# A change to a kernel

A Trainium2 kernel in raw Bass. Each change is traced through the code before it is run; then its result is given, and at the end why.

## The inputs

The reference program's inputs, by name, type and shape:

~~~text
x: float32 [8, 256, 256]
ctx_512: float32 [8, 1601, 64]
L0_xattn_Wq: float32 [2048, 256]
L0_xattn_w_kc_q: float32 [16, 128, 192]
L0_xattn_w_kc_kv: float32 [16, 128, 64]
L0_xattn_W_qr: float32 [16, 192, 64]
L0_xattn_W_kr: float32 [16, 64, 64]
L0_xattn_Wo: float32 [256, 2048]
L0_ffn_W_r: float32 [256, 1]
L0_ffn_b_r: float32 [1]
L0_ffn_W1: float32 [256, 1024]
L0_ffn_b1: float32 [1024]
L0_ffn_W2: float32 [1024, 256]
L0_ffn_b2: float32 [256]
L0_ffn_position_ids: int32 [4, 512]
L0_ffn_cache_position: int32 [512]
L1_xattn_Wq: float32 [256, 256]
L1_xattn_Wkv_expand: float32 [512, 64]
L1_xattn_Wout: float32 [256, 256]
L1_ffn_Wg: float32 [256, 8]
L1_ffn_W1: float32 [8, 256, 352]
L1_ffn_W3: float32 [8, 256, 352]
L1_ffn_W2: float32 [8, 352, 256]
L1_ffn_sw1: float32 [256, 352]
L1_ffn_sw3: float32 [256, 352]
L1_ffn_sw2: float32 [352, 256]
~~~

## The kernel

This version passes the check below. Parts that the changes do not touch are left out, as marked.

~~~python
from contextlib import ExitStack
import numpy as np
import concourse.bass as bass
from concourse import mybir
ALU = mybir.AluOpType
ACT = mybir.ActivationFunctionType
F32 = mybir.dt.float32
F16 = mybir.dt.float16
BF16 = mybir.dt.bfloat16
U32 = mybir.dt.uint32
AX = mybir.AxisListType
P = 128
BF_NP = mybir.dt.np(BF16)
B, S, D = 8, 256, 256
L = 1601
ST = S // P
NT = B * ST
DK = D // P
H0, K0, DC, DCQ, R0 = 16, 128, 64, 192, 64
LT = -(-L // P)
# ... lines 21 to 27 stand in the diff
SHIFT_ROWS = 16
SHIFT_MUL = 1.0 / (SHIFT_ONE * SHIFT_ROWS)
LN_1024 = float(np.log(1024.0))
LIVE = []
def new_semaphore(nc, name):
    LIVE.append(nc.alloc_semaphore(name))
    return LIVE[-1]
# ... lines 35 to 46 left out
def rstd_refined(nc, link, rstd, root, agg, tmp):
# ... lines 48 to 51 left out
    link(nc.vector.tensor_scalar(tmp, tmp, -0.5, 1.5, ALU.mult, ALU.add))
    link(nc.vector.tensor_tensor(rstd, rstd, tmp, ALU.mult))
def phase_weights(nc, ctx, t, keep):
    def sb(name, shape, dt=F32):
        return ctx.enter_context(nc.sbuf_tensor(name, shape, dt))
    def sem(name):
        return new_semaphore(nc, name)
# ... lines 59 to 65 stand in the diff
    wo = sb("a_wo", [P, DK, H0 * K0])
    x = sb("a_x", [P, NT, D])
# ... lines 68 to 77 stand in the diff
    kv = keep["kv"]
    junk = sb("a_junk", [P, DK * DCQ])
# ... lines 80 to 82 left out
    w_scale = sb("a_w_scale", [P, H0])
    m_scale = sb("a_m_scale", [P, H0])
# ... lines 85 to 99 left out
    chain = sem("a_chain")
# ... lines 101 to 107 stand in the diff
                                                  sem("kv_turned"), sem("roped"))
# ... lines 109 to 115 left out
    with nc.Block() as block:
        @block.sync
        def _(sp):
# ... lines 119 to 136 left out
            sp.dma_start(wo[:], t["L0_xattn_Wo"].rearrange("(c e) k -> e c k", e=P)).then_inc(in_o, 16)
# ... lines 138 to 155 stand in the diff
                r = rot[b % 2]
                pool.wait_ge(in_k[b], 32)
                if b >= 2:
                    pool.wait_ge(roped, b - 1)
# ... lines 160 to 166 left out
                if b < POOL_SUMS:
                    nc.gpsimd.tensor_tensor(kv[:, b], kv[:, b], r[:], ALU.add).then_inc(roped, 1)
# ... lines 169 to 238 left out
        def _(act):
# ... lines 240 to 253 left out
            for g in range(H0 // 2):
                n = A_RT + g
                act.wait_ge(a_full, n + 1)
                nc.scalar.activation(rT[:, 2 * g:2 * g + 2, :].rearrange("r h c -> r (h c)"),
                                     psA[n % 4][0:R0, :], ACT.Copy).then_inc(a_done, 1)
            for g in range(H0 // 2):
                n = A_WOT + g
                act.wait_ge(a_full, n + 1)
                nc.scalar.activation(woT[:, 2 * g:2 * g + 2, :].rearrange("k h e -> k (h e)"),
                                     psA[n % 4][:, :], ACT.Copy).then_inc(a_done, 1)
            act.wait_ge(d_done, D_M + N_M)
            for h in range(H0):
                act.wait_ge(norms_ready, H0 + h)
                nc.scalar.activation(junk[0:HALF, 0:2 * DC], m[:, h, :, :].rearrange("p e d -> p (e d)"),
                                     ACT.Square,
                                     accum_out=norms[0:HALF, H0 + h:H0 + h + 1]).then_inc(norms_ready, 1)
# ... lines 270 to 278 left out
        def _(dve):
# ... lines 280 to 293 left out
            for j in range(NT):
                nc.vector.tensor_scalar(x[:, j, :], x[:, j, :], agg[:, j, 0:1], rstd[:, j:j + 1],
                                        ALU.subtract, ALU.mult).then_inc(xln_ready, 1)
            dve.wait_ge(d_full, 1)
            nc.vector.tensor_scalar(nsum[:, 0:H0], psD[0][:, 0:H0], 1e-30, None, ALU.add).then_inc(d_done, 1)
            dve.wait_ge(d_done, 1)
            dve.sem_inc(wsum_ready, 1)
            dve.wait_ge(wnorm_ready, 1)
# ... lines 302 to 317 stand in the diff
                split_rest(2 * g + 1)
# ... lines 319 to 324 stand in the diff
                nc.vector.tensor_copy(wvo[:, 2 * g:2 * g + 2, :].rearrange("p g e -> p (g e)"),
# ... lines 326 to 331 left out
            link(nc.vector.tensor_scalar(bound[:], bound[:], 4.0 * D, 1e-30, ALU.mult, ALU.add))
            dve.sem_inc(b2_ready, 1)
            dve.wait_ge(bound_ready, 1)
            link(nc.vector.reciprocal(bound[:], bound[:]))
# ... lines 336 to 346 stand in the diff
                nc.vector.tensor_tensor(keep["xl"][:, :, 256 * g:256 * (g + 1)],
                                        psD[n % 4][:].rearrange("p (c s) -> p c s", c=DK),
                                        keep["xh"][:, :, 256 * g:256 * (g + 1)], ALU.subtract).then_inc(d_done, 1)
            for b in range(B):
                if b < POOL_SUMS:
                    dve.wait_ge(roped, b + 1)
# ... lines 353 to 358 left out
def phase_context(nc, ctx, t, keep):
    def sb(name, shape, dt=F32):
        return ctx.enter_context(nc.sbuf_tensor(name, shape, dt))
    def sem(name):
        return new_semaphore(nc, name)
# ... lines 364 to 376 left out
    with nc.Block() as block:
        @block.sync
# ... lines 379 to 386 stand in the diff
        def _(pool):
# ... lines 388 to 395 left out
        def _(dve):
# ... lines 397 to 414 left out
            for b in range(B):
                link(nc.vector.tensor_scalar(V[:, b, :, DC:2 * DC], kv[:, b], kscale[:, 0:1], None, ALU.mult))
                nc.vector.scalar_tensor_tensor(out=V[:, b, :, 0:DC], in0=kv[:, b], scalar=kscale[:, 0:1],
                                               in1=V[:, b, :, DC:2 * DC], op0=ALU.mult,
                                               op1=ALU.subtract).then_inc(v_ready, 1)
# ... lines 420 to 435 left out
        def _(act):
            act.dma_start(keep["ident16"][:], t["ident16"]).then_inc(in_ident, 16)
            for n, (b, lo, hi) in enumerate(jobs):
                w = min(hi * P, L) - lo * P
                act.wait_ge(kt_full, n + 1)
                if b % 2 == 0:
                    nc.scalar.activation(KK2[DC:P, b * L + lo * P:b * L + lo * P + w], ps[n % 8][DC:P, 0:w],
                                         ACT.Copy).then_inc(k2_done, 1)
                nc.scalar.activation(KK1[:, b * L + lo * P:b * L + lo * P + w], ps[n % 8][:, 0:w],
                                     ACT.Copy).then_inc(k1_done, 1)
def phase_attention0(nc, ctx, t, keep):
    def sb(name, shape, dt=F32):
        return ctx.enter_context(nc.sbuf_tensor(name, shape, dt))
    def sem(name):
        return new_semaphore(nc, name)
    HALF_L = 400
    TAIL = L - 3 * HALF_L
    AHEAD = 4
    V, KK1, KK2, xh, xl = keep["V"], keep["KK1"], keep["KK2"], keep["xh"], keep["xl"]
    kk1 = sb("c_kk1", [P, L], F16)
    kk2 = sb("c_kk2", [P, L], F16)
    kkm = [sb(f"c_kkm{i}", [P, TAIL], F16) for i in range(2)]
# ... lines 458 to 467 stand in the diff
    rest = [sb(f"c_rest{i}", [P, 4 * S if i < 3 else S], F16) for i in range(4)]
    mcol = sb("c_mcol", [P, ST, DC], F16)
    exp_scale = [sb(f"c_exp_scale{i}", [P, 1]) for i in range(AHEAD)]
    W = 2 * DC + 1
    acc = [sb(f"c_acc{i}", [P, ST, W]) for i in range(2)]
    psS = [ctx.enter_context(nc.psum_tensor(f"c_psS{i}", [P, 1024], F32)) for i in range(2)]
    psM = ctx.enter_context(nc.psum_tensor("c_psM", [P, 2, 512], F32))
    psQ = ctx.enter_context(nc.psum_tensor("c_psQ", [P, 512], F32))
    psV = ctx.enter_context(nc.psum_tensor("c_psV", [P, 512], F32))
# ... lines 477 to 484 stand in the diff
    s_full, exp_done = sem("s_full"), sem("exp_done")
    rest_done = sem("rest_done")
# ... lines 487 to 493 stand in the diff
    N = B * H0
    GROUPS = [(0, 4), (4, 8), (8, 12), (12, 13)]
    CHUNKS = [((0, HALF_L), (HALF_L, HALF_L)), ((L - 2 * TAIL, TAIL), (L - TAIL, TAIL))]
    def head(n):
        return n % H0
    def refill_x(queue, b):
        for i, part in enumerate((xh, xl)):
            queue.dma_start(xb[:, i], part[:, :, bass.ds(b * S, S)]).then_inc(in_xb, 16)
    def refill_maxima(queue, b, half):
        for i, (c0, w) in enumerate(CHUNKS[half]):
            queue.dma_start(kkm[half][i * DC:(i + 1) * DC, 0:w],
                            KK1[DC:P, bass.ds(b * L + c0, w)]).then_inc(in_kkm[half], 16)
    def refill_scores(queue, b, g):
        c0, c1 = GROUPS[g][0] * P, min(GROUPS[g][1] * P, L)
        for part, whole in ((kk1, KK1), (kk2, KK2)):
            queue.dma_start(part[:, c0:c1], whole[:, bass.ds(b * L + c0, c1 - c0)]).then_inc(in_kk[g], 16)
# ... lines 510 to 512 left out
                     ).then_inc(in_v[g], 16)
# ... lines 514 to 533 stand in the diff
                if b is not None and u == 3:
                    sp.wait_ge(s_full, 4 * n + 2)
                    refill_scores(sp, b, 1)
                    sp.wait_ge(s_full, 4 * n + 3)
# ... lines 538 to 547 stand in the diff
                    sp.wait_ge(pv_done, 4 * n + 6)
                    refill_values(sp, b, 1)
# ... lines 550 to 557 stand in the diff
                if b is not None and u == 3:
                    sp.wait_ge(pv_done, 4 * n + 7)
                    refill_values(sp, b, 2)
                sp.wait_ge(pv_drained, n + 2)
                sp.dma_start(t["acc_scr"][n], acc[u % 2][:]).then_inc(sent[u % 2], 16)
                if b is not None and u == 3:
                    refill_values(sp, b, 3)
# ... lines 565 to 573 stand in the diff
                sp.wait_ge(sent[u], 16 + 16 * (H0 // 2))
            sp.dma_start(keep["wvo"], t["wvo_scr"]).then_inc(keep["in_wvo"], 16)
            sp.dma_start(keep["acc0"].rearrange("p h s w -> p h (s w)"),
                         t["acc_scr"][0:H0].rearrange("h p s w -> p h (s w)")).then_inc(keep["in_acc0"], 16)
# ... lines 578 to 611 stand in the diff
                if k == 0 and not (isinstance(n, int) and n == 0):
                    pe.wait_ge(shift_done, n)
                if not (isinstance(n, int) and n == 0 and k == 0):
                    pe.wait_ge(mx_done, 4 * n + k)
                for i, (c0, w) in enumerate(CHUNKS[half]):
                    rows = slice(i * DC, (i + 1) * DC)
                    mm = pe.matmul(psM[:, i, 0:w], q1[slot][rows, st * P:(st + 1) * P],
                                   kkm[half][rows, 0:w], start=True, stop=True)
                mm.then_inc(mx_full, 1)
            def shift(n):
                for st in range(ST):
                    mm = pe.transpose(shiftT[:, st, :], mcol[:, st, :], ident16[:])
                mm.then_inc(shift_full, 1)
            def scores(n, g, slot, part=None):
                lo, hi = GROUPS[g]
                k0, k1 = part or (0, 2 * (hi - lo))
# ... lines 628 to 638 left out
            def values(n, g, part=None):
# ... lines 640 to 645 left out
                high = prob[g][:].bitcast(BF16).rearrange("p (c t) -> p c t", t=2)[:, :, 1]
                for i in range(lo + t0, lo + t1):
                    r = P if i < LT - 1 else LLAST
                    for st in range(ST):
                        c0 = (i - lo) * S + st * P
                        pe.matmul(psV[:, st * W:(st + 1) * W], high[0:r, c0:c0 + P],
                                  vb[0:r, i, :],
                                  start=(i == 0 and st == 0), stop=False, skip_group_check=True)
                        mm = pe.matmul(psV[:, st * W + DC:(st + 1) * W], rest[g][0:r, c0:c0 + P],
                                       vb[0:r, i, DC:W],
                                       start=False, stop=(i == LT - 1), skip_group_check=True)
# ... lines 657 to 682 stand in the diff
                pe.wait_ge(in_v[g], 16)
            scores(0, 0, 0)
# ... lines 685 to 690 stand in the diff
                        if i == 1:
# ... lines 692 to 700 stand in the diff
                        if i == 2:
                            maxima(n + 2, 0, s2)
                        scores(n + 1, 0, s1, (2 * i, 2 * i + 2))
# ... lines 704 to 717 stand in the diff
            def exp(n, g, slot):
# ... lines 719 to 724 left out
                nc.scalar.activation(prob[g][0:r, 0:w], psS[g % 2][0:r, 0:w], ACT.Exp, bias=keep["ln1024"][0:r, :],
                                     scale=exp_scale[slot][0:r, :]).then_inc(exp_done, 1)
# ... lines 727 to 730 left out
            act.sem_inc(exp_done, 2)
# ... lines 732 to 739 stand in the diff
                    n = AHEAD * j + u
                    exp(n, 1, u)
                    exp(n, 2, u)
# ... lines 743 to 772 stand in the diff
                dve.wait_ge(in_kkm[(k + 1) % 2], 32 * ((n + (k + 1) // 4) // H0) + 32)
                w = CHUNKS[half][0][1]
                nc.vector.tensor_reduce(mxp[:, st, half:half + 1], psM[:, :, 0:w], AX.XY,
                                        ALU.max).then_inc(mx_done, 1)
            def join(n, slot):
                dve.wait_ge(mx_done, 4 * n + 4)
                nc.vector.tensor_scalar(exp_scale[slot][:], keep["qk_scale"][:, bass.ds(head(n), 1)], 1.0, None,
                                        ALU.mult).then_inc(mx_joined, 1)
                nc.vector.tensor_reduce(mx, mxp, AX.X, ALU.max).then_inc(mx_joined, 1)
                dve.wait_ge(mx_joined, 2 * n + 2)
                if not isinstance(n, int) or n > 0:
                    dve.wait_ge(shift_full, n)
                m = mx.unsqueeze(2).broadcast_to([P, ST, SHIFT_ROWS])
                nc.vector.tensor_scalar(mcol[:, :, 0:SHIFT_ROWS], m, -SHIFT_MUL, None,
                                        ALU.mult).then_inc(mcol_done, 1)
                dve.wait_ge(mcol_done, 2 * n + 1)
# ... lines 789 to 818 stand in the diff
                lo, hi = GROUPS[g]
# ... lines 820 to 822 left out
                high = prob[g][:].bitcast(BF16).rearrange("p (c t) -> p c t", t=2)[:, :, 1]
                nc.gpsimd.tensor_tensor(rest[g][0:r, 0:w], prob[g][0:r, 0:w], high[0:r, 0:w],
                                        ALU.subtract).then_inc(rest_done, 1)
# ... lines 826 to 833 left out
def phase_project0(nc, ctx, t, keep, x):
    def sb(name, shape, dt=F32):
        return ctx.enter_context(nc.sbuf_tensor(name, shape, dt))
    def sem(name):
        return new_semaphore(nc, name)
    W = 2 * DC + 1
    G = H0 // 2
    wvo = keep["wvo"]
# ... lines 842 to 943 left out
class Norm:
    POOL_TILES = 3
    def __init__(self, nc, ctx, t, x, xn, xT, tag, banks):
        def sb(name, shape, dt=F32):
            return ctx.enter_context(nc.sbuf_tensor(tag + name, shape, dt))
        def sem(name):
            return new_semaphore(nc, tag + name)
# ... lines 951 to 1019 left out
FT = DFF // P
# ... lines 1021 to 1024 left out
def phase_ffn0(nc, ctx, t, x, xn, xT):
    def sb(name, shape, dt=F32):
        return ctx.enter_context(nc.sbuf_tensor("e_" + name, shape, dt))
    def sem(name):
        return new_semaphore(nc, "e_" + name)
# ... lines 1030 to 1039 left out
    w2 = sb("w2", [P, FT, D])
    rows = sb("rows", [P, NT * P])
# ... lines 1042 to 1046 left out
    slot = sb("slot", [P, NT])
# ... lines 1048 to 1221 left out
def phase_qkv1(nc, ctx, t, x, xn, xT, qT, kT, v, vm):
    def sb(name, shape, dt=F32):
        return ctx.enter_context(nc.sbuf_tensor("f_" + name, shape, dt))
    def sem(name):
        return new_semaphore(nc, "f_" + name)
# ... lines 1227 to 1334 left out
def phase_attention1(nc, ctx, t, x, qT, kT, v, vm):
    def sb(name, shape, dt=F32):
        return ctx.enter_context(nc.sbuf_tensor("g_" + name, shape, dt))
    def sem(name):
        return new_semaphore(nc, "g_" + name)
# ... lines 1340 to 1355 left out
    psS = [ctx.enter_context(nc.psum_tensor(f"g_psS{i}", [P, 1024], F32)) for i in range(2)]
# ... lines 1357 to 1385 left out
    with nc.Block() as block:
# ... lines 1387 to 1427 left out
        def _(pe):
            def scores(b, k, u):
                js, w, st = unit(k)
                hh = k // 3
                slot = psS[k % 2]
# ... lines 1433 to 1435 left out
                j0, step = js[0], js[1] - js[0]
                for i in range(2):
                    rows = slice(i * 64, (i + 1) * 64)
# ... lines 1439 to 1568 left out
        def _(dve):
            def maxima(b, k):
                n = UNITS * b + k
                dve.wait_ge(s_full, n + 1)
                if not isinstance(n, int) or n >= 2:
                    dve.wait_ge(exp_done, n)
                nh = len(heads(k))
                nc.vector.tensor_reduce(bias[k % 2][:, 0:nh], psS[k % 2][:].rearrange("p (h k) -> p h k", h=nh),
                                        AX.X, ALU.max, negate=True).then_inc(bias_ready, 1)
# ... lines 1578 to 1595 left out
            def add(b):
                dve.wait_ge(p_full, b + 1)
                rows = x[:, bass.ds(b * ST, ST), :]
# ... lines 1599 to 1632 left out
def phase_moe(nc, ctx, t, x, xn, xT):
    def sb(name, shape, dt=F32):
        return ctx.enter_context(nc.sbuf_tensor("m_" + name, shape, dt))
    def sem(name):
        return new_semaphore(nc, "m_" + name)
    FTN = len(FT1)
# ... lines 1639 to 1649 left out
    w2 = [sb(f"w2_{i}", [P, FTN, D]) for i in range(2)]
# ... lines 1651 to 1668 left out
    slot = sb("slot", [P, NT])
# ... lines 1670 to 1673 left out
    psH = [ctx.enter_context(nc.psum_tensor(f"m_psH{i}", [P, 512], F32)) for i in range(4)]
# ... lines 1675 to 1678 left out
    zeroed, chain, const = sem("zeroed"), sem("chain"), sem("const")
# ... lines 1680 to 1685 left out
    stored = [sem(f"stored{i}") for i in range(2)]
# ... lines 1687 to 1697 left out
    with nc.Block() as block:
        @block.sync
        def _(sp):
# ... lines 1701 to 1711 left out
            def weights(e, u):
# ... lines 1713 to 1763 left out
        def _(pe):
            def hidden(n, a1, a3, moving, part):
                for f in ((0,), (1, 2))[part]:
                    f0, fw = FT1[f]
                    slot = psH[f]
# ... lines 1769 to 1799 left out
            def own(e, j, u, last):
# ... lines 1801 to 1839 left out
        def _(act):
# ... lines 1841 to 1853 left out
            def own(e, u, last=None):
# ... lines 1855 to 1879 left out
        def _(dve):
# ... lines 1881 to 1936 left out
            nc.vector.tensor_copy(s_idx[:], slot[:]).then_inc(idx_ready, 1)
# ... lines 1938 to 1947 left out
            def add_own(j0, j1):
                for j in range(j0, j1):
                    nc.vector.scalar_tensor_tensor(out=x[:, j, :], in0=back[:, j, :], scalar=gate[:, j:j + 1],
                                                   in1=x[:, j, :], op0=ALU.mult, op1=ALU.add).then_inc(x_final, 1)
# ... lines 1952 to 1959 left out
            add_shared(n, i)
# ... lines 1961 to 1968 stand in the diff
    "oe_scr": (E1 * CAP1, D),
}
def tables():
    def rope(length, dim):
        e = np.arange(0, dim, 2, dtype=np.float32) / np.float32(dim)
        inv = (np.float32(1.0) / np.power(10000.0, e.astype(np.float64)).astype(np.float32)).astype(np.float32)
        f = (np.arange(length, dtype=np.float32)[:, None] * inv[None, :]).astype(np.float64)
        return (np.repeat(np.sin(f), 2, axis=1).astype(np.float32),
                np.repeat(np.cos(f), 2, axis=1).astype(np.float32))
# ... lines 1978 to 1986 stand in the diff
        full = np.zeros((LT * P, DC), np.float32)
        full[:L] = tab
        tabs[name] = full.reshape(LT, P, DC).transpose(1, 0, 2)
    tabs["ident"] = np.eye(P, dtype=np.float32)
    tabs["upper"] = np.triu(np.ones((P, P), np.float32)).astype(BF_NP)
    tabs["iota"] = np.broadcast_to(np.arange(P, dtype=np.float32), (P, P))
# ... lines 1993 to 2001 left out
def build(nc, t):
    LIVE.clear()
    with ExitStack() as whole:
        def sb(ctx, name, shape, dt=F32):
            return ctx.enter_context(nc.sbuf_tensor(name, shape, dt))
# ... lines 2007 to 2010 left out
        wvo = kv[:, n_acc:n_acc + H0 // 2 * D].rearrange("p (g d) -> p g d", g=H0 // 2)
        layer0 = whole.enter_context(ExitStack())
        keep = {
            "qscale": sb(layer0, "qscale", [P, H0]),
            "qk_scale": sb(layer0, "qk_scale", [P, H0]),
            "k_unscale": k_unscale,
            "acc0": acc0,
# ... lines 2018 to 2024 stand in the diff
            "kv": kv.rearrange("p (b t d) -> p b t d", b=B, t=LT),
            "xh": sb(layer0, "xh", [P, DK, B * S], F16),
            "xl": sb(layer0, "xl", [P, DK, B * S], F16),
# ... lines 2028 to 2037 stand in the diff
        keep["KK2"] = sb(layer0, "KK2", [P, B * L], F16)
# ... lines 2039 to 2042 left out
        layer0.close()
# ... lines 2044 to 2083 left out
~~~

## The check

Each version is built for the chip and then run in the instruction-level simulator with its race detector on. The run must end, and the outputs must be finite and agree with the reference within bounds. A version can fail by a data race, a semaphore race, a deadlock, NaN or inf, wrong values, a read of memory that it has not written, or a refusal by the build. The simulator fills memory that was never written with NaN and refuses most reads of bytes that still belong to an earlier tile.

## Change 1, to the kernel above

~~~diff
--- before.py
+++ after.py
@@ -21,7 +21,9 @@
 LLAST = L - (LT - 1) * P
 HALF = DCQ // 2
 EPS = 1e-5
-W2_PAD = 16
+NP0 = H0 // 2
+PQ = 3 * P
+REM = HALF - (P - HALF)
 QK_TOP = 2.0 ** 14
 W_TOP = 2.0 ** 12
 SHIFT_ONE = 2.0 ** 15
@@ -59,7 +61,9 @@
     wqk = sb("a_wqk", [P, H0 * (D + DCQ)])
     wq = wqk[:, 0:H0 * D].rearrange("p (h d) -> p h d", h=H0)
     wkcq = wqk[:, H0 * D:H0 * (D + DCQ)].rearrange("p (h q) -> p h q", h=H0)
-    w2p = wqk[:, 0:H0 * DK * DCQ].bitcast(F16).rearrange("p (h t q) -> p h t q", h=H0, t=2)
+    w2p = wqk[:, 0:H0 * DK * DCQ].bitcast(F16).rearrange("p (g q) -> p g q", g=NP0)
+    wA = w2p[:, :, 0:8 * P].rearrange("p g (t a k) -> p g t a k", t=2, k=P)
+    wR = w2p[:, :, 8 * P:12 * P].rearrange("p g (t a k) -> p g t a k", t=2, k=REM)
     wqr = sb("a_wqr", [HALF, H0, 2, R0])
     wkr = sb("a_wkr", [DC, H0, R0])
     wkckv = sb("a_wkckv", [P, H0, DC])
@@ -68,10 +72,9 @@
     w2 = sb("a_w2", [P, H0, DK * DCQ])
     rT = sb("a_rT", [R0, H0, DCQ + DC])
     m = sb("a_m", [HALF, H0, 2, DC])
-    m2 = w2[0:HALF].rearrange("p h q -> p (h q)")[:, 0:H0 * 4 * DC].rearrange("p (h a b d) -> p h a b d",
-                                                                            h=H0, a=2, b=2)
     woT = sb("a_woT", [P, H0, D])
     wvo = sb("a_wvo", [P, H0 // 2, D])
+    mzero = wvo[:].rearrange("p g d -> p (g d)")[:, 0:PQ]
     rot = [sb(f"a_rot{i}", [P, LT, DC]) for i in range(2)]
     cosk = sb("a_cosk", [P, LT, DC])
     sink = sb("a_sink", [P, LT, DC])
@@ -101,7 +104,8 @@
     consts, agg_done = sem("a_consts"), sem("a_agg_done")
     var_ready, root_ready, xln_ready = sem("var_ready"), sem("root_ready"), sem("xln_ready")
     norms_ready, b2_ready, bound_ready = sem("norms_ready"), sem("b2_ready"), sem("bound_ready")
-    m2_ready, stored = sem("m2_ready"), sem("a_stored")
+    m_scaled, stored = sem("m_scaled"), sem("a_stored")
+    mzero_ready, m_cleared = sem("mzero_ready"), sem("m_cleared")
     wsum_ready, wnorm_ready, w2p_done, xh_done = (sem("wsum_ready"), sem("wnorm_ready"), sem("w2p_done"),
                                                   sem("xh_done"))
     in_t, kv_zeroed, rotated, kv_turned, roped = (sem("in_t"), sem("kv_zeroed"), sem("rotated"),
@@ -138,18 +142,30 @@
             sp.dma_start(wkckv[:], t["L0_xattn_w_kc_kv"].rearrange("h k d -> k h d")).then_inc(in_o, 16)
             for b in range(1, B):
                 load_context(b)
-            sp.wait_ge(w2p_done, 2 * H0)
-            sp.dma_start(t["w2_scr"].rearrange("h p c -> p h c"),
-                         wqk[:, 0:H0 * DK * DCQ].rearrange("p (h c) -> p h c", h=H0)).then_inc(stored, 16)
+            sp.wait_ge(mzero_ready, 1)
+            sp.dma_start(t["m_scr"].rearrange("g p c -> p g c"),
+                         mzero.unsqueeze(1).broadcast_to([P, NP0, PQ])).then_inc(m_cleared, 16)
+            sp.wait_ge(w2p_done, 3 * H0)
+            sp.dma_start(t["w2_scr"].rearrange("g p c -> p g c"),
+                         wqk[:, 0:H0 * DK * DCQ].rearrange("p (g c) -> p g c", g=NP0)).then_inc(stored, 16)
             sp.wait_ge(d_done, D_NM)
             sp.dma_start(t["wvo_scr"], wvo[:]).then_inc(stored, 16)
-            sp.wait_ge(m2_ready, 2)
-            sp.dma_start(t["m_scr"].rearrange("h p c -> p h c"),
-                         m2.rearrange("p h a b d -> p h (a b d)")).then_inc(stored, 16)
-            sp.wait_ge(stored, 48)
+            sp.wait_ge(m_cleared, 16)
+            sp.wait_ge(m_scaled, 1)
+            mp = m[:].rearrange("p (g u) e d -> p g u e d", u=2)
+            for e in range(2):
+                c0 = e * P
+                sp.dma_start(t["m_scr"][:, 0:HALF, c0:c0 + DC].rearrange("g p d -> p g d"),
+                             mp[:, :, 0, e, :]).then_inc(stored, 16)
+                sp.dma_start(t["m_scr"][:, HALF:P, c0 + DC:c0 + 2 * DC].rearrange("g p d -> p g d"),
+                             mp[0:P - HALF, :, 1, e, :]).then_inc(stored, 16)
+                sp.dma_start(t["m_scr"][:, e * REM:(e + 1) * REM, 2 * P + DC:PQ].rearrange("g p d -> p g d"),
+                             mp[P - HALF:HALF, :, 1, e, :]).then_inc(stored, 16)
+            sp.wait_ge(stored, 16 * 8)
         @block.gpsimd
         def _(pool):
             nc.gpsimd.memset(kv[:, :, LT - 1, :], 0.0).then_inc(kv_zeroed, 1)
+            nc.gpsimd.memset(mzero, 0.0).then_inc(mzero_ready, 1)
             pool.wait_ge(in_t, 32)
             h = DC // 2
             for b in range(B):
@@ -302,16 +318,22 @@
             link(nc.vector.reciprocal(w_scale[:], w_norm[:]))
             link(nc.vector.tensor_scalar(w_scale[:], w_scale[:], W_TOP, None, ALU.mult))
             dve.wait_ge(a_done, H0)
+            def pieces(h, part):
+                g, rows = h // 2, w2[:, h, :].rearrange("p (a k) -> p a k", k=HALF)
+                if h % 2 == 0:
+                    return [(wA[:, g, part, :, 0:HALF], rows)]
+                return [(wA[:, g, part, :, HALF:P], rows[:, :, 0:P - HALF]),
+                        (wR[:, g, part, :, :], rows[:, :, P - HALF:HALF])]
             def split(h):
-                nc.vector.tensor_scalar(w2p[:, h, 0, :], w2[:, h, :], w_scale[:, h:h + 1], None,
-                                        ALU.mult).then_inc(w2p_done, 1)
+                for out, rows in pieces(h, 0):
+                    nc.vector.tensor_scalar(out, rows, w_scale[:, h:h + 1], None, ALU.mult).then_inc(w2p_done, 1)
             def split_rest(h):
-                dve.wait_ge(w2p_done, H0 + h)
-                nc.vector.scalar_tensor_tensor(out=w2p[:, h, 1, :], in0=w2[:, h, :], scalar=w_scale[:, h:h + 1],
-                                               in1=w2p[:, h, 0, :], op0=ALU.mult,
-                                               op1=ALU.subtract).then_inc(w2p_done, 1)
+                for (out, rows), (high, _) in zip(pieces(h, 1), pieces(h, 0)):
+                    nc.vector.scalar_tensor_tensor(out=out, in0=rows, scalar=w_scale[:, h:h + 1], in1=high,
+                                                   op0=ALU.mult, op1=ALU.subtract).then_inc(w2p_done, 1)
             for h in range(H0):
                 split(h)
+            dve.wait_ge(w2p_done, 3 * NP0)
             for g in range(N_M):
                 n = D_M + g
                 split_rest(2 * g)
@@ -319,6 +341,7 @@
                 dve.wait_ge(d_full, n + 1)
                 nc.vector.tensor_copy(m[:, 2 * g:2 * g + 2, :, :].rearrange("p h e d -> p (h e d)"),
                                       psD[n % 4][0:HALF, 0:4 * DC]).then_inc(d_done, 1)
+            dve.wait_ge(m_cleared, 16)
             for g in range(N_VO):
                 n = D_VO + g
                 dve.wait_ge(d_full, n + 1)
@@ -336,11 +359,9 @@
             link(nc.vector.tensor_scalar(keep["qscale"][:], bound[:], QK_TOP, None, ALU.mult))
             link(nc.vector.tensor_tensor(m_scale[:], keep["qscale"][:], w_norm[:], ALU.mult))
             link(nc.vector.tensor_scalar(m_scale[:], m_scale[:], 1.0 / W_TOP, None, ALU.mult))
-            for k in range(2):
-                nc.vector.tensor_tensor(
-                    m2[:, :, :, k, :], m[:],
-                    m_scale[0:HALF, :].unsqueeze(2).unsqueeze(3).broadcast_to([HALF, H0, 2, DC]),
-                    ALU.mult).then_inc(m2_ready, 1)
+            nc.vector.tensor_tensor(
+                m[:], m[:], m_scale[0:HALF, :].unsqueeze(2).unsqueeze(3).broadcast_to([HALF, H0, 2, DC]),
+                ALU.mult).then_inc(m_scaled, 1)
             for g in range(N_XT):
                 n = D_XT + g
                 dve.wait_ge(xh_done, g + 1)
@@ -379,8 +400,9 @@
         def _(sp):
             for i, part in enumerate((keep["xh"], keep["xl"])):
                 sp.dma_start(keep["xb"][:, i], part[:, :, 0:S]).then_inc(keep["in_xb"], 16)
-            sp.dma_start(keep["w2s"][:, 0:DK * DCQ], t["w2_scr"][0]).then_inc(keep["in_w2"], 16)
-            sp.dma_start(keep["ms"][:], t["m_scr"][0].rearrange("p (a b) -> p a b", a=2)).then_inc(keep["in_m"], 16)
+            sp.dma_start(keep["w2s"][:, 0:4 * P], t["w2_scr"][0, :, 0:4 * P]).then_inc(keep["in_wA"], 16)
+            sp.dma_start(keep["w2s"][:, 4 * P:6 * P], t["w2_scr"][0, :, 4 * P:6 * P]).then_inc(keep["in_wR"], 16)
+            sp.dma_start(keep["ms"][:], t["m_scr"][0].rearrange("p (a b) -> p a b", a=3)).then_inc(keep["in_m"], 16)
             sp.dma_start(keep["tabA"][:], t["tabA"]).then_inc(keep["in_tab"], 16)
             sp.dma_start(keep["tabB"][:], t["tabB"]).then_inc(keep["in_tab"], 16)
         @block.gpsimd
@@ -458,10 +480,11 @@
     vb = sb("c_vb", [P, LT, 2 * DC + 1], F16)
     ident16 = keep["ident16"]
     tabA, tabB, w2s, ms, xb = (keep[name] for name in ("tabA", "tabB", "w2s", "ms", "xb"))
-    in_tab, in_w2, in_m, in_xb = (keep[name] for name in ("in_tab", "in_w2", "in_m", "in_xb"))
-    w2p = w2s[:].bitcast(F16)
-    ropeB = sb("c_ropeB", [HALF, 2, S])
-    roped = sb("c_roped", [HALF, 2, S])
+    in_tab, in_wA, in_wR, in_m, in_xb = (keep[name] for name in ("in_tab", "in_wA", "in_wR", "in_m", "in_xb"))
+    wA = w2s[:, 0:4 * P].bitcast(F16).rearrange("p (t c e k) -> p t c e k", t=2, c=DK, e=2)
+    wR = w2s[:, 4 * P:6 * P].bitcast(F16).rearrange("p (t c k) -> p t c k", t=2, c=DK)
+    ropeB = sb("c_ropeB", [P, 3, S])
+    roped = sb("c_roped", [P, 3, S])
     q1 = [sb(f"c_q1_{i}", [P, S], F16) for i in range(AHEAD)]
     q2 = [sb(f"c_q2_{i}", [P, S], F16) for i in range(AHEAD)]
     prob = [sb(f"c_prob{i}", [P, 4 * S if i < 3 else S]) for i in range(4)]
@@ -477,8 +500,9 @@
     mxp = psM[:, 0, HALF_L + DC + 4:HALF_L + DC + 4 + 2 * ST].rearrange("p (s h) -> p s h", s=ST)
     mx = psM[:, 0, HALF_L + DC + 4 + 2 * ST:HALF_L + DC + 4 + 3 * ST]
     shiftT = psM[0:DC, :, HALF_L:HALF_L + DC].bitcast(F16)
-    qb_full, rope_done, qk_full = sem("qb_full"), sem("rope_done"), sem("qk_full")
-    rope_added = sem("rope_added")
+    qA_full, qR_full, qk_full = sem("qA_full"), sem("qR_full"), sem("qk_full")
+    turnA, turnR = sem("turnA"), sem("turnR")
+    ropedA, ropedR = sem("ropedA"), sem("ropedR")
     qh_done, ql_done = sem("qh_done"), sem("ql_done")
     mx_full, mx_done, mx_joined, mcol_done = sem("mx_full"), sem("mx_done"), sem("mx_joined"), sem("mcol_done")
     shift_full, shift_done = sem("shift_full"), sem("shift_done")
@@ -487,7 +511,7 @@
     pv_done = sem("pv_done")
     pv_drained = sem("pv_drained")
     sent = [sem(f"sent{i}") for i in range(2)]
-    zeroed, pad_zeroed = sem("c_zeroed"), sem("pad_zeroed")
+    zeroed = sem("c_zeroed")
     in_kk = [sem(f"in_kk{g}") for g in range(4)]
     in_v = [sem(f"in_v{g}") for g in range(4)]
     in_kkm = [sem(f"in_kkm{i}") for i in range(2)]
@@ -514,20 +538,27 @@
     with nc.Block() as block:
         @block.sync
         def _(sp):
-            def load_w2(n):
-                sp.dma_start(w2s[:, 0:DK * DCQ], t["w2_scr"][head(n)]).then_inc(in_w2, 16)
-            def load_m(n):
-                sp.dma_start(ms[:], t["m_scr"][head(n)].rearrange("p (a b) -> p a b", a=2)).then_inc(in_m, 16)
+            def load_wA(p):
+                sp.dma_start(w2s[:, 0:4 * P], t["w2_scr"][p % NP0, :, 0:4 * P]).then_inc(in_wA, 16)
+            def load_wR(p):
+                sp.dma_start(w2s[:, 4 * P:6 * P], t["w2_scr"][p % NP0, :, 4 * P:6 * P]).then_inc(in_wR, 16)
+            def load_m(p):
+                sp.dma_start(ms[:], t["m_scr"][p % NP0].rearrange("p (a b) -> p a b", a=3)).then_inc(in_m, 16)
             for half in range(2):
                 refill_maxima(sp, 0, half)
-            for n in range(AHEAD - 1):
-                sp.wait_ge(qb_full, n + 1)
-                load_w2(n + 1)
-                sp.wait_ge(qk_full, n + 1)
-                load_m(n + 1)
+            for p in range(2):
+                sp.wait_ge(qA_full, p + 1)
+                load_wA(p + 1)
+                sp.wait_ge(qR_full, p + 1)
+                load_wR(p + 1)
+                sp.wait_ge(qk_full, p + 1)
+                load_m(p + 1)
             sp.sem_inc(sent[0], 16)
             sp.sem_inc(sent[1], 16)
-            def step(n, u, b=None):
+            def step(n, p, u, b=None):
+                if b is not None and u == 0:
+                    sp.wait_ge(qR_full, p)
+                    refill_x(sp, b)
                 if b is not None and u == 2:
                     sp.wait_ge(mx_full, 4 * (n + 1) + 4)
                     refill_maxima(sp, b, 1)
@@ -538,10 +569,12 @@
                     refill_scores(sp, b, 2)
                     sp.wait_ge(pv_done, 4 * n + 5)
                     refill_values(sp, b, 0)
-                sp.wait_ge(qb_full, n + 4)
-                if b is not None and u == 0:
-                    refill_x(sp, b)
-                load_w2(n + 4)
+                if u % 2 == 0:
+                    sp.wait_ge(qA_full, p + 1)
+                    load_wA(p + 1)
+                else:
+                    sp.wait_ge(qR_full, p + 1)
+                    load_wR(p + 1)
                 if b is not None and u == 3:
                     sp.wait_ge(s_full, 4 * n + 4)
                     refill_scores(sp, b, 3)
@@ -550,8 +583,9 @@
                 if b is not None and u == 2:
                     sp.wait_ge(s_full, 4 * (n + 1) + 1)
                     refill_scores(sp, b, 0)
-                sp.wait_ge(qk_full, n + 4)
-                load_m(n + 4)
+                if u % 2 == 1:
+                    sp.wait_ge(qk_full, p + 1)
+                    load_m(p + 1)
                 if b is not None and u == 1:
                     sp.wait_ge(mx_full, 4 * (n + 2) + 3)
                     refill_maxima(sp, b, 0)
@@ -565,9 +599,9 @@
             def batch_steps(b, following):
                 with sp.Fori(0, H0 // AHEAD - 1) as j:
                     for u in range(AHEAD):
-                        step(b * H0 + j * AHEAD + u, u)
+                        step(b * H0 + j * AHEAD + u, b * NP0 + j * (AHEAD // 2) + (AHEAD + u) // 2, u)
                 for u in range(AHEAD):
-                    step(b * H0 + (H0 - AHEAD + u), u, following)
+                    step(b * H0 + (H0 - AHEAD + u), b * NP0 + (H0 + u) // 2, u, following)
             with sp.Fori(0, B - 1) as b:
                 batch_steps(b, b + 1)
             for u in range(2):
@@ -578,34 +612,41 @@
             batch_steps(B - 1, 0)
             for u in range(2):
                 sp.wait_ge(sent[u], 16 + 16 * (N // 2))
-            sp.wait_ge(in_w2, 16 * (N + 4))
+            sp.wait_ge(in_wA, 16 * (N // 2 + 3))
+            sp.wait_ge(in_wR, 16 * (N // 2 + 3))
             for g in range(4):
                 sp.wait_ge(in_kk[g], 32 * (B + 1))
                 sp.wait_ge(in_v[g], 16 * (B + 1))
             for half in range(2):
                 sp.wait_ge(in_kkm[half], 32 * (B + 1))
             sp.wait_ge(in_xb, 32 * (B + 1))
-            sp.wait_ge(in_m, 16 * (N + 4))
+            sp.wait_ge(in_m, 16 * (N // 2 + 3))
         @block.tensor
         def _(pe):
-            def q_big(n, e, maxima_of=None):
-                if e == 0:
-                    pe.wait_ge(in_w2, 16 * (n + 1))
+            def q_rows(out, weights, maxima_of):
                 for c in range(DK):
-                    c0 = c * DCQ + e * HALF
                     for i, (w, x) in enumerate(((0, 0), (0, 1), (1, 0))):
                         if maxima_of is not None and c == DK - 1 and i == 2:
                             pe.wait_ge(mcol_done, 2 * maxima_of + 2)
-                        mm = pe.matmul(psQ[:, e * S:(e + 1) * S],
-                                       w2p[:, w * DK * DCQ + c0:w * DK * DCQ + c0 + P], xb[:, x, c, :],
+                        mm = pe.matmul(out, weights[:, w, c], xb[:, x, c, :],
                                        start=(c == 0 and i == 0), stop=(c == DK - 1 and i == 2))
-                if e == 1:
-                    mm.then_inc(qb_full, 1)
-            def q_lat(n):
-                pe.wait_ge(rope_added, n + 1)
-                pe.wait_ge(in_m, 16 * (n + 1))
-                for e in range(2):
-                    mm = pe.matmul(psQ[:, 0:S], ms[:, e, :], roped[:, e, :], start=(e == 0), stop=(e == 1))
+                return mm
+            def q_first(p, maxima_of=None):
+                pe.wait_ge(in_xb, 32 * (p // NP0) + 32)
+                pe.wait_ge(in_wA, 16 * (p + 1))
+                pe.wait_ge(ql_done, 2 * p)
+                pe.wait_ge(qh_done, 4 * p)
+                q_rows(psQ[:, 0:S], wA[:, :, :, 0], None)
+                q_rows(psQ[:, S:2 * S], wA[:, :, :, 1], maxima_of).then_inc(qA_full, 1)
+            def q_second(p, maxima_of=None):
+                pe.wait_ge(in_wR, 16 * (p + 1))
+                pe.wait_ge(ropedA, p + 1)
+                q_rows(psQ[:, 0:S], wR, maxima_of).then_inc(qR_full, 1)
+            def q_lat(p):
+                pe.wait_ge(ropedR, p + 1)
+                pe.wait_ge(in_m, 16 * (p + 1))
+                for e in range(3):
+                    mm = pe.matmul(psQ[:, S:2 * S], ms[:, e, :], roped[:, e, :], start=(e == 0), stop=(e == 2))
                 mm.then_inc(qk_full, 1)
             def maxima(n, k, slot):
                 st, half = divmod(k, 2)
@@ -657,26 +698,22 @@
                 if lo + t1 == hi:
                     mm.then_inc(pv_done, 1)
             pe.sem_inc(pv_done, 4)
-            pe.wait_ge(in_xb, 32)
-            pe.wait_ge(pad_zeroed, 1)
-            q_big(0, 0)
-            q_big(0, 1)
+            q_first(0)
+            q_second(0)
             q_lat(0)
-            for n in range(2):
-                pe.wait_ge(qh_done, n + 1)
-                if n == 0:
-                    for i in range(2):
-                        pe.wait_ge(in_kkm[i], 32)
-                maxima(n, 0, n)
-                pe.wait_ge(ql_done, n + 1)
-                q_big(n + 1, 0)
-                q_big(n + 1, 1)
-                for k in range(1, 4 - n):
-                    maxima(n, k, n)
-                if n == 0:
-                    pe.wait_ge(mcol_done, 2)
-                    shift(0)
-                q_lat(n + 1)
+            pe.wait_ge(qh_done, 4)
+            for i in range(2):
+                pe.wait_ge(in_kkm[i], 32)
+            maxima(0, 0, 0)
+            q_first(1)
+            for k in range(1, 4):
+                maxima(0, k, 0)
+            q_second(1)
+            pe.wait_ge(mcol_done, 2)
+            shift(0)
+            for k in range(3):
+                maxima(1, k, 1)
+            q_lat(1)
             pe.wait_ge(shift_done, 1)
             for g in range(4):
                 pe.wait_ge(in_kk[g], 32)
@@ -685,6 +722,7 @@
             with pe.Fori(0, N // AHEAD) as j:
                 for u in range(AHEAD):
                     n = AHEAD * j + u
+                    p = (AHEAD // 2) * j + (AHEAD + u) // 2
                     s1, s2 = (u + 1) % AHEAD, (u + 2) % AHEAD
                     scores(n, 1, u)
                     for i in range(4):
@@ -692,9 +730,10 @@
                             maxima(n + 1, 3, s1)
                         scores(n, 2, u, (2 * i, 2 * i + 2))
                         values(n, 0, (i, i + 1))
-                    pe.wait_ge(ql_done, n + 3)
-                    q_big(n + 3, 0)
-                    q_big(n + 3, 1, maxima_of=n + 1)
+                    if u % 2 == 0:
+                        q_first(p, maxima_of=n + 1)
+                    else:
+                        q_second(p, maxima_of=n + 1)
                     shift(n + 1)
                     scores(n, 3, u)
                     for i in range(4):
@@ -704,14 +743,19 @@
                         values(n, 1, (i, i + 1))
                     values(n, 2)
                     maxima(n + 2, 1, s2)
-                    q_lat(n + 3)
+                    if u % 2 == 1:
+                        q_lat(p)
                     values(n, 3)
                     maxima(n + 2, 2, s2)
         @block.scalar
         def _(act):
-            def q_high(n, slot):
-                act.wait_ge(qk_full, n + 1)
-                nc.scalar.activation(q1[slot][:], psQ[:, 0:S], ACT.Copy).then_inc(qh_done, 1)
+            def q_high(p, slot):
+                act.wait_ge(qk_full, p + 1)
+                for r0 in (0, DC):
+                    for u in range(2):
+                        k0 = r0 if u == 0 else DC - r0
+                        nc.scalar.activation(q1[slot + u][k0:k0 + DC, :], psQ[u * DC:(u + 1) * DC, S:2 * S],
+                                             ACT.Copy).then_inc(qh_done, 1)
             def shift_copy(n, slot):
                 act.wait_ge(shift_full, n + 1)
                 nc.scalar.activation(q2[slot][0:DC, :].rearrange("p (s c) -> p s c", s=ST), shiftT, ACT.Copy).then_inc(shift_done, 1)
@@ -732,8 +776,7 @@
             act.sem_inc(pv_drained, 1)
             q_high(0, 0)
             shift_copy(0, 0)
-            q_high(1, 1)
-            q_high(2, 2)
+            q_high(1, 2)
             exp(0, 0, 0)
             with act.Fori(0, N // AHEAD) as j:
                 for u in range(AHEAD):
@@ -743,30 +786,42 @@
                     shift_copy(n + 1, (u + 1) % AHEAD)
                     exp(n, 3, u)
                     exp(n + 1, 0, (u + 1) % AHEAD)
-                    q_high(n + 3, (u + 3) % AHEAD)
+                    if u % 2 == 1:
+                        q_high((AHEAD // 2) * j + (AHEAD + u) // 2, u - 1)
                     act.wait_ge(pv_done, 4 * n + 8)
                     act.wait_ge(sent[u % 2], 16 * (2 * j + u // 2) + 16)
                     nc.scalar.activation(acc[u % 2][:].rearrange("p s w -> p (s w)"), psV[:, 0:ST * W],
                                          ACT.Copy).then_inc(pv_drained, 1)
         @block.vector
         def _(dve):
-            def rope(n):
-                dve.wait_ge(qb_full, n + 1)
-                if not isinstance(n, int) or n > 0:
-                    dve.wait_ge(qk_full, n)
+            def rope_first(p):
+                dve.wait_ge(qA_full, p + 1)
+                if not isinstance(p, int) or p > 0:
+                    dve.wait_ge(qk_full, p)
                 for e in range(2):
-                    nc.vector.tensor_tensor(ropeB[:, 1 - e, :], psQ[0:HALF, e * S:(e + 1) * S],
-                                            tabB[:, e * S:(e + 1) * S], ALU.mult).then_inc(rope_done, 1)
-                dve.wait_ge(rope_done, 3 * n + 2)
-                nc.vector.tensor_tensor(psQ[0:HALF, :], psQ[0:HALF, :], tabA[:], ALU.mult).then_inc(rope_done, 1)
-                dve.wait_ge(rope_done, 3 * n + 3)
-                nc.vector.tensor_tensor(roped[:].rearrange("p e s -> p (e s)"), psQ[0:HALF, :],
-                                        ropeB[:].rearrange("p e s -> p (e s)"), ALU.add).then_inc(rope_added, 1)
-            def q_low(n, slot):
-                dve.wait_ge(qh_done, n + 1)
-                dve.wait_ge(in_xb, 32 * ((n + 1) // H0) + 32)
-                nc.vector.tensor_tensor(q2[slot][DC:P, :], psQ[DC:P, 0:S], q1[slot][DC:P, :],
-                                        ALU.subtract).then_inc(ql_done, 1)
+                    nc.vector.tensor_tensor(ropeB[:, 1 - e, :], psQ[:, e * S:(e + 1) * S],
+                                            tabB[:, e * S:(e + 1) * S], ALU.mult).then_inc(turnA, 1)
+                dve.wait_ge(turnA, 3 * p + 2)
+                nc.vector.tensor_tensor(psQ[:], psQ[:], tabA[:, 0:2 * S], ALU.mult).then_inc(turnA, 1)
+                dve.wait_ge(turnA, 3 * p + 3)
+                nc.vector.tensor_tensor(roped[:, 0:2, :].rearrange("p e s -> p (e s)"), psQ[:],
+                                        ropeB[:, 0:2, :].rearrange("p e s -> p (e s)"), ALU.add).then_inc(ropedA, 1)
+            def rope_second(p):
+                dve.wait_ge(qR_full, p + 1)
+                for e in range(2):
+                    rows, other = slice(e * REM, (e + 1) * REM), slice((1 - e) * REM, (2 - e) * REM)
+                    nc.vector.tensor_tensor(ropeB[other, 2, :], psQ[rows, 0:S], tabB[rows, 2 * S:3 * S],
+                                            ALU.mult).then_inc(turnR, 1)
+                dve.wait_ge(turnR, 3 * p + 2)
+                nc.vector.tensor_tensor(psQ[:, 0:S], psQ[:, 0:S], tabA[:, 2 * S:3 * S], ALU.mult).then_inc(turnR, 1)
+                dve.wait_ge(turnR, 3 * p + 3)
+                nc.vector.tensor_tensor(roped[:, 2, :], psQ[:, 0:S], ropeB[:, 2, :], ALU.add).then_inc(ropedR, 1)
+            def q_low(p, slot):
+                dve.wait_ge(qh_done, 4 * p + 2)
+                for u in range(2):
+                    rows = slice(u * DC, (u + 1) * DC)
+                    nc.vector.tensor_tensor(q2[slot + u][DC:P, :], psQ[rows, S:2 * S], q1[slot + u][rows, :],
+                                            ALU.subtract).then_inc(ql_done, 1)
             def reduce_max(n, k):
                 st, half = divmod(k, 2)
                 dve.wait_ge(mx_full, 4 * n + k + 1)
@@ -789,30 +844,35 @@
                 nc.vector.scalar_tensor_tensor(out=mcol[:, :, SHIFT_ROWS:2 * SHIFT_ROWS], in0=m,
                                                scalar=-SHIFT_MUL, in1=mcol[:, :, 0:SHIFT_ROWS],
                                                op0=ALU.mult, op1=ALU.subtract).then_inc(mcol_done, 1)
-            nc.vector.memset(w2s[:, DK * DCQ:], 0.0).then_inc(pad_zeroed, 1)
             nc.vector.memset(mcol[:], 0.0).then_inc(zeroed, 1)
             dve.wait_ge(zeroed, 1)
             dve.wait_ge(in_tab, 32)
-            rope(0)
+            rope_first(0)
+            rope_second(0)
             q_low(0, 0)
-            for n in range(2):
-                reduce_max(n, 0)
-                rope(n + 1)
-                reduce_max(n, 1)
-                reduce_max(n, 2)
-                if n == 0:
-                    reduce_max(0, 3)
-                    join(0, 0)
-                q_low(n + 1, n + 1)
+            reduce_max(0, 0)
+            rope_first(1)
+            for k in range(1, 4):
+                reduce_max(0, k)
+            join(0, 0)
+            rope_second(1)
+            for k in range(3):
+                reduce_max(1, k)
+            q_low(1, 2)
             with dve.Fori(0, N // AHEAD) as j:
                 for u in range(AHEAD):
                     n = AHEAD * j + u
+                    p = (AHEAD // 2) * j + (AHEAD + u) // 2
                     reduce_max(n + 1, 3)
                     join(n + 1, (u + 1) % AHEAD)
-                    rope(n + 3)
+                    if u % 2 == 0:
+                        rope_first(p)
+                    else:
+                        rope_second(p)
                     for k in range(3):
                         reduce_max(n + 2, k)
-                    q_low(n + 3, (u + 3) % AHEAD)
+                    if u % 2 == 1:
+                        q_low(p, u - 1)
         @block.gpsimd
         def _(pool):
             def rest_of(n, g):
@@ -1961,8 +2021,8 @@
             dve.wait_ge(y_done, 2 * n + 4)
             add_own(NT - 4, NT)
 SCRATCH = {
-    "w2_scr": (H0, P, DK * DCQ),
-    "m_scr": (H0, HALF, 4 * DC),
+    "w2_scr": (NP0, P, DK * PQ),
+    "m_scr": (NP0, P, PQ),
     "wvo_scr": (P, H0 // 2, D),
     "acc_scr": (B * H0, P, ST, 2 * DC + 1),
     "xd_scr": (E1 * CAP1, D),
@@ -1978,9 +2038,12 @@
     sin_q, cos_q = rope(S, DCQ)
     sin_k, cos_k = rope(L, DC)
     sq, cq = sin_q.T, cos_q.T
+    def paired(low, high):
+        own, k = np.arange(P) % HALF, P - HALF
+        return np.concatenate([low[own], high[own], np.concatenate([low[k:], high[k:]])], axis=1)
     tabs = {
-        "tabA": np.concatenate([cq[:HALF], cq[HALF:]], axis=1),
-        "tabB": np.concatenate([sq[HALF:], -sq[:HALF]], axis=1),
+        "tabA": paired(cq[:HALF], cq[HALF:]),
+        "tabB": paired(sq[HALF:], -sq[:HALF]),
     }
     sgn = np.concatenate([-sin_k[:, :DC // 2], sin_k[:, DC // 2:]], axis=1)
     for name, tab in (("cosk", cos_k), ("sink", sgn)):
@@ -2018,7 +2081,7 @@
             "wvo": wvo,
             "in_acc0": new_semaphore(nc, "in_acc0"),
             "in_wvo": new_semaphore(nc, "in_wvo"),
-            **{name: new_semaphore(nc, name) for name in ("in_tab", "in_w2", "in_m", "in_xb")},
+            **{name: new_semaphore(nc, name) for name in ("in_tab", "in_wA", "in_wR", "in_m", "in_xb")},
             "amax": sb(layer0, "amax", [P, B]),
             "ln1024": sb(layer0, "ln1024", [P, 1]),
             "ident16": sb(layer0, "ident16_sb", [P, P], F16),
@@ -2028,10 +2091,10 @@
         }
         with ExitStack() as ctx:
             phase_weights(nc, ctx, t, keep)
-        keep["tabA"] = sb(layer0, "c_tabA", [HALF, 2 * S])
-        keep["tabB"] = sb(layer0, "c_tabB", [HALF, 2 * S])
-        keep["w2s"] = sb(layer0, "c_w2s", [P, DK * DCQ + W2_PAD])
-        keep["ms"] = sb(layer0, "c_ms", [HALF, 2, P])
+        keep["tabA"] = sb(layer0, "c_tabA", [P, 3 * S])
+        keep["tabB"] = sb(layer0, "c_tabB", [P, 3 * S])
+        keep["w2s"] = sb(layer0, "c_w2s", [P, DK * PQ])
+        keep["ms"] = sb(layer0, "c_ms", [P, 3, P])
         keep["xb"] = sb(layer0, "c_xb", [P, 2, DK, S], F16)
         keep["V"] = sb(layer0, "V", [P, B, LT, 2 * DC + 1], F16)
         keep["KK1"] = sb(layer0, "KK1", [P, B * L], F16)
~~~

### Trace

1. The diff, hunk by hunk.
- Constants: `NP0`=8, `PQ`=384, `REM`=64; `W2_PAD` goes.
- `w2p` is recut per head pair into `wA` and `wR` over `wqk`; `m2` goes; `mzero` aliases `wvo`.
- Semaphores `m_scaled`, `mzero_ready`, `m_cleared`.
- SP: clears `m_scr`, then six partial stores of `m`; Pool: memset of `mzero`.
- DVE: `pieces`, `split`, `split_rest`, wait `3 * NP0`, wait on `m_cleared`, in-place scaling of `m`.
- Context: three loads into `w2s` and `ms`.
- Attention 0: `ropeB`, `roped` become [P,3,S]; `psQ` schedule per pair; `in_wA`, `in_wR`, `qA_full`, `qR_full`, `turnA`, `turnR`, `ropedA`, `ropedR`; pad memset removed.
- SP `step` gains `p`; PE, ACT and DVE use `q_first`, `q_second`, `q_lat`, `q_high`, `q_low` per pair.
- Scratch shapes, `tabA`/`tabB`, `keep` allocations.

2. Weight layout. `w2p` holds 6144 fp32 = 12288 fp16, so 1536 per pair. `wA` takes 1024 = 2·4·128 and `wR` 512 = 2·4·64. The consumer reads `w2s[:, 0:4 * P]` as (t 2, c 2, e 2, k 128) and `4 * P:6 * P` as (t 2, c 2, k 128). The producer's a is (c e), so k 128 in `wR` is e·64+k. That matches `rows = slice(e * REM, ...)`. All 1536 slots are written: 0:96 by the even head, 96:128 and `wR` by the odd head. Layout closes.

3. `w2p_done`. `split` adds 1 for an even head and 2 for an odd one: 24 over 16 heads, equal to `3 * NP0`. `split_rest` adds 24 more, giving 48 = `3 * H0`, which SP awaits. Other users of the semaphore, if any, are left out.

4. Does `mzero` collide with `wvo`? Pool writes it, SP waits `mzero_ready`, the DMA reads it, and DVE runs `dve.wait_ge(m_cleared, 16)` before the first `wvo` copy. The six stores also wait on `m_cleared`, so the zeros land first. `stored` counts 2+6 = 8 increments of 16, the awaited 128. SP needs DVE for none of the printed lines before the clear.

5. Contents of `m_scr`. Chunk e has rows 0:96 in columns e·128+0:64 and rows 96:128, from m rows 0:32 of the odd head, in the next 64. Chunk 2 has rows e·64 onward, from m rows 32:96, in columns 320:384. This is exactly the row order of `psQ`. Zeros fill the rest. The in-place scaling follows `m_scale`, derived through `bound`; ACT's squares feed `norms` earlier. The exact wait between them lies in omitted lines.

6. Tables. `own` = arange(128) % 96 gives rows 96:128 the entries 0:32; the third block is low[32:] over high[32:], 64+64 rows. For e=0, `rope_second` writes `ropeB[64:128]` from `psQ[0:64]` times low[32:]. The rotation agrees with the old one.

7. Space. Growth is 1024+1024+1472+512 in `keep` and 2048 in attention, 6080 bytes. Attention 0's printed tiles come to about 43,900 bytes. The visible `keep` tiles are about 134,300 (`kv` 26,624 if fp32, `xh`/`xl` 16,384, `KK1`/`KK2` 51,232, `V` 26,832 and smaller ones). About 178,200 is well below the 208 KiB usable. The context phase's own tiles are omitted.

8. Weight loads. Context loads p=0, the prologue p=1 and 2, and 64 steps load p=3 to 66: 67 = `N // 2 + 3`. At n=0, `p`=2: SP waits `qA_full` 3 and loads pair 3. At n=1 it waits `qR_full` 3 and `qk_full` 3. `q_first(3)` comes at n=2. In the tail of batch b, u=0 gives p=8b+8, which is n/2+2 for n=16b+12. Only one load is in flight per semaphore. PE's last pair is 65.

9. `xb`. At u=0 of the tail SP waits `qR_full` 8b+8, meaning pair 8b+7 has finished reading. `q_first(8b+8)` waits 32(b+1)+32, the count after that refill. The last is 288 = 32·9. SP's earlier `pv_drained` wait concerns step 16b+11, already issued by PE. No cycle.

10. Prologue. DVE runs `rope_first(0)`, `rope_second(0)`, `q_low(0)`; PE's `q_first(1)` waits `ql_done` 2 and `qh_done` 4. DVE reduces (0,0), then `rope_first(1)`; PE's `q_second(1)` waits `ropedA` 2. `shift(0)` waits `mcol_done` 2, `maxima(1,0)` waits `shift_done` 1, and ACT supplies it after `q_high(0, 0)`. All proceed.

11. Steady loop. At u=1, `q_high(2j+2, 0)` overwrites `q1[0]`, `q1[1]` after `exp(n, 3, u)`, whose scores are complete. `q_first(2j+2)` at u=0 awaits pair 2j+1, so `maxima(4j+2, 0)` has its `q1`. At u=3 slots 2 and 3 are replaced likewise. `roped` is protected by `qk_full` p in `rope_first`.

12. `psQ` between PE and DVE. It is 512 fp32, one bank. `q_second` waits `ropedA`, `q_lat` waits `ropedR`, `q_first` waits `ql_done` 2p and `qh_done` 4p. Each `start=True` follows a closed group, so clearing bits loses nothing. `w2s` now has 768 columns and the loads of `0:4 * P` and `4 * P:6 * P` fill them all, so removing `pad_zeroed` exposes no unwritten data.

13. `psQ` between ACT and DVE. `q_high` runs four activations: (r0=0,u=0) rows 0:64 to `q1[slot][0:64]`; (0,1) rows 64:128 to `q1[slot+1][64:128]`; (64,0) rows 0:64 to `q1[slot][64:128]`; (64,1) rows 64:128 to `q1[slot+1][0:64]`. The `q1` halves `q_low` reads come from the first two, so `dve.wait_ge(qh_done, 4 * p + 2)` covers the data. Does it cover the bank? For p=0, `qh_done`=2 releases DVE, which reads `psQ[0:64, S:2 * S]`. ACT has no wait before its third activation and reads the same rows of the same bank. Nothing orders the two. The Trainium skill's PSUM page says that any two different engines on one bank and quadrant at once collide, a ScalarE read with a VectorE read included.

14. Can a later wait separate them? `q_first` awaits `qh_done` 4p, but that holds PE only. DVE's second subtraction reads rows 64:128 while ACT's fourth activation may read the same rows. The old `q_low` waited `qh_done, n + 1` after a single activation, so it was closed. The pair is unordered at p=0 and at every later pair.

15. Legality of the shifted operands. `q_low` has one PSUM and one SBUF input, and starts are 0 or 64. `rope_second` likewise has one SBUF input. The Trainium skill forbids neither.

16. Weighing. Layout, counts and cycles close; wrong values or a hang find no support. The one open place is the ACT/DVE overlap on `psQ`, reached first in the prologue at pair 0. It is a read against a read, so the failure depends on the detector applying the bank rule to reads. The forecast is a PSUM bank conflict there, with real doubt.

Verdict before the run: it fails with a data race (chance of passing: 46 in 100).

### Result

The version failed with a data race.

~~~text
PsumBankConflict: PSUM bank conflict (core 0): DVE READ(c_psQ) and the earlier Activation READ(c_psQ) both use PSUM bank 6, partitions 0-31, and nothing orders them: the earlier instruction is Activation instruction #116 and engine DVE is only synchronized with Activation instructions through #115.
Prior Instruction I-2281 : ACT Activation out=[dt.float16@c_q1_0_set+16384:[[256, 64], [1, 256]]] in=[dt.float32@c_psQ_set+256:[[512, 64], [1, 256]], 0, 1, 0] func=ActivationFunctionType.Copy  update:S[qh_done]++1
Current Instruction I-2523 : DVE TensorTensor wait:S[qh_done]>=2 out=[dt.float16@c_q2_0_set+16384:[[256, 64], [1, 256]]] in=[dt.float32@c_psQ_set+256:[[512, 64], [1, 256]], dt.float16@c_q1_0_set:[[256, 64], [1, 256]]] op=AluOpType.subtract  update:S[ql_done]++1
~~~

## Trying a fix

Step 13 found it: Activation #116 is the third copy of `q_high(0, 0)`, while DVE's wait for 2 covers only through #115. Both read bank 6, partitions 0-31. `q_low` must await all four copies, which also orders the fourth against its second subtraction.

~~~diff
--- before.py
+++ after.py
@@ -818,5 +818,5 @@
                 nc.vector.tensor_tensor(roped[:, 2, :], psQ[:, 0:S], ropeB[:, 2, :], ALU.add).then_inc(ropedR, 1)
             def q_low(p, slot):
-                dve.wait_ge(qh_done, 4 * p + 2)
+                dve.wait_ge(qh_done, 4 * p + 4)
                 for u in range(2):
                     rows = slice(u * DC, (u + 1) * DC)
~~~

After 4p+4 no ACT read of `psQ` for that pair remains, and PE's next `q_first` already awaits both engines. The added increments come from two activations that wait on nothing further, so no cycle appears. The remaining risk is a later fault hidden by the stop at pair 0, such as wrong values from the new layout or a race in the left-out scaling order. The printed counts close, so a pass is likelier. Chance of passing: 85 in 100.

The patched version passed the check.

The run confirms the cure in the simulator; the patched version was not run on a chip. Awaiting `4 * p + 4` orders both subtractions after the copies of their rows. It gives up the overlap of the first subtraction with the fourth copy, which reads other quadrants. Waits for `4 * p + 3` before the first subtraction and `4 * p + 4` before the second would likely keep it.

## Why change 1 failed

The Trainium skill's page on PSUM decides the case: ScalarE and VectorE may not use one bank and quadrant at once, reads included. No byte of data is raced over.

On a chip (not run) the skill page measured ScalarE read against VectorE read as raising `PSUM_COLLISION`, with mostly wrong data in colliding readers. Where the two reads overlap in time, the run would be harmed.

The passing kernel had one activation per head, and `q_low` waited for it.

The trace in hindsight. Step 13 decided it, and step 14's second overlap, the fourth activation against the second subtraction on rows 64:128, is the same fault, closed in the patched version by the same wait. The recounted figures hold: 24 and 48 for `w2p_done`, 128 for `stored`, 67 weight loads, 288 for `in_xb`, and 6080 bytes of growth.

The first result settles step 16's doubt whether the detector applies the bank rule to two reads: it does. The patched version's pass bears out that step's view that wrong values or a hang had no support. Steps 3, 5 and 7 leaned in part on left-out lines, and said so.

To carry over. When one engine uses a PSUM bank and quadrant in several instructions and another engine uses it too, check that each of those instructions is ordered before or after the other engine's access, reads included, and not just those that produce the data the other engine needs.
